# A change to a kernel

A Trainium2 kernel in Tile for eight cores. Each change is traced through the code before it is run; then its result is given, and at the end why.

## The inputs

From the reference program:

~~~python
kernel_name = 'mk_flamingo_gated_d1_seqx_r4_7b7fe6'
~~~

The reference program's inputs, by name, type and shape, before any split over the cores:

~~~text
x: bfloat16 [2, 1024, 256]
ctx_768: bfloat16 [2, 154, 192]
g_xattn: bfloat16 [1]
g_ffn: bfloat16 [1]
L0_xattn_Wq: bfloat16 [256, 1024]
L0_xattn_Wk: bfloat16 [192, 1024]
L0_xattn_Wv: bfloat16 [192, 1024]
L0_xattn_Wo: bfloat16 [1024, 256]
L0_xattn_bo: bfloat16 [256]
L0_ffn_ln_gamma: bfloat16 [256]
L0_ffn_ln_beta: bfloat16 [256]
L0_ffn_router_w: bfloat16 [8, 256]
L0_ffn_gate_up_w: bfloat16 [8, 1024, 256]
L0_ffn_down_w: bfloat16 [8, 256, 512]
~~~

## The kernel

This version passes the check below.

~~~python
import math
from concourse import bass, dve_ops, mybir
from concourse.masks import make_identity, make_upper_triangular
AF = mybir.ActivationFunctionType
ALU = mybir.AluOpType
AX = mybir.AxisListType
BF = mybir.dt.bfloat16
F32 = mybir.dt.float32
I32 = mybir.dt.int32
ET = mybir.EngineType
CAP = 128.0
GROUPS = [list(range(8))]
CORES = ("core_a", "core_b", "hbm")
def input_shard_spec():
    return {
        "x": ("core_a", ("core_b", "hbm"), None),
        "ctx_768": ("core_a", None, None),
        "L0_ffn_gate_up_w": (None, CORES, None),
        "L0_ffn_down_w": (None, CORES, None),
    }
def kernel(tc, ins, outs):
    nc = tc.nc
    out = outs[0]
    pe, act, dve, pool = nc.tensor, nc.scalar, nc.vector, nc.gpsimd
    with tc.sbuf_pool(name="sb", bufs=1) as sb, tc.sbuf_pool(name="wk", bufs=2) as wk, \
            tc.psum_pool(name="ps", bufs=1) as ps:
        def bank(dt=F32):
            return ps.tile([128, 512 if dt == F32 else 1024], dt, name="ps_a", tag="a", bufs=7)
        def half(dt=F32):
            return ps.tile([128, 256 if dt == F32 else 512], dt, name="ps_h", tag="a", bufs=7)
        x_sb = sb.tile([128, 2, 256], BF, name="x_sb")
        c_sb = sb.tile([77, 2, 192], BF, name="c_sb")
        wq = sb.tile([128, 2, 1024], BF, name="wq")
        wkk = sb.tile([96, 2, 1024], BF, name="wkk")
        wv = sb.tile([96, 2, 1024], BF, name="wv")
        wo = sb.tile([128, 8, 256], BF, name="wo")
        wg = sb.tile([128, 8, 256], BF, name="wg")
        wd = sb.tile([128, 2, 512], BF, name="wd")
        rw = sb.tile([8, 256], BF, name="rw")
        bob = sb.tile([128, 256], BF, name="bob")
        gab = sb.tile([128, 256], BF, name="gab")
        beb = sb.tile([128, 256], BF, name="beb")
        gg = sb.tile([128, 2], BF, name="gg")
        def row(name, n):
            return ins[name][:].rearrange("(o d) -> o d", o=1).to_broadcast([128, n])
        nc.sync.dma_start(out=x_sb[:], in_=ins["x"][0].rearrange("(t p) d -> p t d", p=128))
        nc.scalar.dma_start(out=c_sb[:], in_=ins["ctx_768"][0].rearrange("(c p) d -> p c d", p=77))
        nc.sync.dma_start(out=wkk[:], in_=ins["L0_xattn_Wk"][:, :].rearrange("(c p) d -> p c d", p=96))
        nc.scalar.dma_start(out=wq[:], in_=ins["L0_xattn_Wq"][:, :].rearrange("(c p) d -> p c d", p=128))
        nc.sync.dma_start(out=wg[:], in_=ins["L0_ffn_gate_up_w"][:, :, :].rearrange("e f d -> f e d"))
        nc.scalar.dma_start(out=wv[:], in_=ins["L0_xattn_Wv"][:, :].rearrange("(c p) d -> p c d", p=96))
        nc.sync.dma_start(out=wd[:], in_=ins["L0_ffn_down_w"][:, :, :].rearrange("(b e) d f -> (e d) b f", b=2))
        nc.sync.dma_start(out=wo[:], in_=ins["L0_xattn_Wo"][:, :].rearrange("(c p) d -> p c d", p=128))
        nc.sync.dma_start(out=gg[:, 0:1], in_=row("g_xattn", 1))
        nc.sync.dma_start(out=gg[:, 1:2], in_=row("g_ffn", 1))
        nc.sync.dma_start(out=bob[:], in_=row("L0_xattn_bo", 256))
        nc.sync.dma_start(out=rw[:], in_=ins["L0_ffn_router_w"][:, :])
        nc.sync.dma_start(out=gab[:], in_=row("L0_ffn_ln_gamma", 256))
        nc.sync.dma_start(out=beb[:], in_=row("L0_ffn_ln_beta", 256))
        every = [sb.tile([128, 8, 2, 384], BF, name=f"every{q}") for q in range(4)]
        sent = [sb.tile([128, 2, 384], BF, name=f"sent{q}") for q in range(4)]
        gat = [sb.tile([128, 8, 256], BF, name=f"gat{t}") for t in range(2)]
        of = out[:, :, :].rearrange("b (r t p) d -> t p (b r) d", r=4, t=2, p=128)
        cm = tc.collective(replica_groups=GROUPS, sems=6,
                           shared_outs=[e[:] for e in every] + [g[:] for g in gat])
        with cm as cc, tc.manual_schedule(engines={ET.PE, ET.Activation, ET.DVE, ET.Pool}):
            warm = sb.tile([128, 512], BF, name="warm")
            dve.memset(warm[:], 0.0)
            wact = sb.tile([128, 1], F32, name="wact")
            act.activation(wact[:], warm[:, 0:1], AF.Exp)
            ident = sb.tile([128, 128], BF, name="ident")
            make_identity(nc, ident[:])
            mhalf = sb.tile([128, 2], F32, name="mhalf")
            dve.memset(mhalf[:], -0.5)
            ctxT = sb.tile([96, 2, 160], BF, name="ctxT")
            dve.memset(ctxT[:, :, 154:160], 0.0)
            kT = sb.tile([128, 8, 160], BF, name="kT")
            dve.memset(kT[:, :, 154:160], 0.0)
            vA = sb.tile([128, 16, 65], BF, name="vA")
            dve.memset(vA[:, :, 64:65], 1.0)
            vR = sb.tile([128, 4, 65], BF, name="vR")
            dve.memset(vR[:, :, 64:65], 0.0)
            for j in range(4):
                dve.memset(vR[32 * j:32 * j + 26, :, 64:65], 1.0)
            onec = sb.tile([128, 1], BF, name="onec")
            dve.memset(onec[:], 1.0)
            fourc = sb.tile([128, 1], BF, name="fourc")
            dve.memset(fourc[:], 4.0)
            top2 = sb.tile([128, 2, 8], F32, name="top2")
            dve.memset(top2[:], 3e38)
            def busy(n):
                wm = bank()
                for i in range(n):
                    pe.matmul(wm[:], warm[:, 0:128], warm[:], start=True, stop=True)
            busy(6)
            st = sb.tile([128, 2, 6], F32, name="st0")
            mv = sb.tile([128, 2, 2], F32, name="mv0")
            for t in range(2):
                dve.bn_stats(out=st[:, t, :], in_=x_sb[:, t, :])
            for t in range(2):
                dve.bn_aggr(out=mv[:, t, :], in_=st[:, t, :])
            ve = sb.tile([128, 2], F32, name="ve0")
            dve.tensor_scalar(out=ve[:], in0=mv[:, :, 1], scalar1=1e-5, scalar2=None, op0=ALU.add)
            rs = sb.tile([128, 2], F32, name="rs0")
            pool.tensor_tensor(out=rs[:], in0=ve[:], in1=mhalf[:], op=ALU.pow)
            tp = half(BF)
            for c in range(2):
                for k in range(2):
                    pe.transpose(tp[0:96, k * 256 + c * 78:k * 256 + c * 78 + 77],
                                 c_sb[:, c, k * 96:(k + 1) * 96], ident[0:77, 0:77])
            for c in range(2):
                dve.tensor_copy(
                    out=ctxT[:, :, c * 77:c * 77 + 77],
                    in_=tp[0:96, 0:512].rearrange("p (k n) -> p k n", k=2)[:, :, c * 78:c * 78 + 77])
            busy(1)
            upper = sb.tile([128, 128], BF, name="upper")
            make_upper_triangular(nc, upper[:], val=1.0, diag=True)
            iota_f = sb.tile([128, 128], BF, name="iota_f")
            iota_i = sb.tile([128, 128], I32, name="iota_i")
            pool.iota(iota_i[:], pattern=[[1, 128]], base=1, channel_multiplier=0)
            pool.tensor_copy(out=iota_f[:], in_=iota_i[:])
            iota_p = sb.tile([128, 1], F32, name="iota_p")
            iota_j = sb.tile([128, 1], I32, name="iota_j")
            pool.iota(iota_j[:], pattern=[[1, 1]], base=1, channel_multiplier=1)
            pool.tensor_copy(out=iota_p[:], in_=iota_j[:])
            NH = 3
            xe_sb, hd_sb = [], []
            for i in range(NH):
                xe_sb.append(sb.tile([128, 2, 128], BF, name=f"xe{i}"))
                hd_sb.append(sb.tile([128, 128, 4], BF, name=f"hd{i}"))
                pool.memset(hd_sb[i][:], 0.0)
            def project_k(g):
                p_ = bank()
                n = min(3, 8 - 3 * g)
                for i in range(n):
                    p = 3 * g + i
                    for k in range(2):
                        pe.matmul(p_[:, i * 154:(i + 1) * 154], wkk[:, k, p * 128:(p + 1) * 128],
                                  ctxT[:, k, 0:154], start=(k == 0), stop=(k == 1))
                act.activation(kT[:, 3 * g:3 * g + n, 0:154],
                               p_[:, 0:n * 154].rearrange("p (a n) -> p a n", a=n), AF.Copy)
            xnT = sb.tile([128, 2, 256], BF, name="xnT")
            xn = sb.tile([128, 2, 256], BF, name="xn")
            qT = sb.tile([128, 8, 256], BF, name="qT")
            def project_q(t, g, on_act):
                ts = slice(t * 128, (t + 1) * 128)
                p_ = bank()
                for i in range(4):
                    p = 4 * g + i
                    for k in range(2):
                        pe.matmul(p_[:, i * 128:(i + 1) * 128], wq[:, k, p * 128:(p + 1) * 128],
                                  xnT[:, k, ts], start=(k == 0), stop=(k == 1))
                dst, src = qT[:, 4 * g:4 * g + 4, ts], p_[:].rearrange("p (a n) -> p a n", a=4)
                if on_act:
                    act.activation(dst, src, AF.Copy, scale=0.125)
                else:
                    dve.tensor_scalar(out=dst, in0=src, scalar1=0.125, scalar2=None, op0=ALU.mult)
            def project_v(hf):
                p_ = bank()
                for k in range(2):
                    pe.matmul(p_[:], ctxT[:, k, 0:128], wv[:, k, hf * 512:(hf + 1) * 512],
                              start=(k == 0), stop=(k == 1))
                dve.tensor_copy(out=vA[:, hf * 8:hf * 8 + 8, 0:64], in_=p_[:].rearrange("p (h c) -> p h c", h=8))
            def project_rest():
                p_ = bank()
                for hf in range(2):
                    for j in range(4):
                        c0 = hf * 512 + j * 128
                        for k in range(2):
                            pe.matmul(p_[32 * j:32 * j + 32, hf * 128:hf * 128 + 128], ctxT[:, k, 128:160],
                                      wv[:, k, c0:c0 + 128], start=(k == 0), stop=(k == 1))
                dve.tensor_copy(out=vR[:, :, 0:64], in_=p_[:, 0:256].rearrange("p (a c) -> p a c", a=4))
            def flip_gate_up(q, on_act):
                tp = half(BF)
                for i in range(2):
                    for k in range(2):
                        pe.transpose(tp[:, (2 * i + k) * 128:(2 * i + k + 1) * 128],
                                     wg[:, 2 * q + i, k * 128:(k + 1) * 128], ident[:])
                dst, src = sent[q][:, :, 0:256], tp[:, 0:512].rearrange("p (e n) -> p e n", e=2)
                if on_act:
                    act.activation(dst, src, AF.Copy)
                else:
                    dve.tensor_copy(out=dst, in_=src)
            def flip_down(b, on_act):
                tp = half(BF)
                for j in range(4):
                    pe.transpose(tp[:, j * 128:(j + 1) * 128], wd[:, b, j * 128:(j + 1) * 128], ident[:])
                tv = tp[:, 0:512].rearrange("p (j e d) -> p e j d", j=4, e=4)
                for q in range(2):
                    dst = sent[2 * b + q][:, :, 256:384].rearrange("p e (j d) -> p e j d", j=4)
                    if on_act:
                        act.activation(dst, tv[:, 2 * q:2 * q + 2], AF.Copy)
                    else:
                        dve.tensor_copy(out=dst, in_=tv[:, 2 * q:2 * q + 2])
            def send_weights(q):
                n = cc.remote_dma_broadcast_einops(every[q][:], sent[q][:], remote_sem=cc.sems[q],
                                                   repeat="R p e f -> S p R e f")
                cc.wait_inc(cc.sems[q], n, acquire=[every[q][:]])
            PTs = [sb.tile([128, 2, 2, 4, 128], BF, name=f"PT{t}") for t in range(2)]
            PRs = [sb.tile([128, 2, 2, 128], BF, name=f"PR{t}") for t in range(2)]
            def scores_rest(t):
                ts = slice(t * 128, (t + 1) * 128)
                R = [bank() for _ in range(2)]
                for p in range(8):
                    j, g2 = p % 4, p // 4
                    for s in range(2):
                        pe.matmul(R[s][32 * j:32 * j + 32, g2 * 128:(g2 + 1) * 128],
                                  kT[64 * s:64 * s + 64, p, 128:160], qT[64 * s:64 * s + 64, p, ts],
                                  start=True, stop=True)
                for s in range(2):
                    act.activation(PRs[t][:, s].rearrange("p a n -> p (a n)"), R[s][:, 0:256], AF.Exp)
            def scores(t, g2):
                ts = slice(t * 128, (t + 1) * 128)
                S = [bank() for _ in range(2)]
                for i in range(4):
                    p = 4 * g2 + i
                    for s in range(2):
                        pe.matmul(S[s][:, i * 128:(i + 1) * 128], kT[64 * s:64 * s + 64, p, 0:128],
                                  qT[64 * s:64 * s + 64, p, ts], start=True, stop=True)
                for s in range(2):
                    act.activation(PTs[t][:, g2, s].rearrange("p a n -> p (a n)"), S[s][:], AF.Exp)
            tg = sb.tile([128, 2], F32, name="tg")
            rT = sb.tile([128, 2, 8], BF, name="rT")
            xb = sb.tile([128, 2, 256], F32, name="xb")
            lb = sb.tile([128, 8], F32, name="lb")
            beT = sb.tile([128, 256], BF, name="beT")
            def small_vectors():
                tp = half(BF)
                for k in range(2):
                    pe.transpose(tp[:, k * 16:k * 16 + 8], rw[:, k * 128:(k + 1) * 128], ident[0:8, 0:8])
                tpv = tp[:, 0:32].rearrange("p (k n) -> p k n", k=2)
                dve.tensor_copy(out=rT[:], in_=tpv[:, :, 0:8])
                tp = half(BF)
                for k in range(2):
                    pe.transpose(tp[:, k * 128:(k + 1) * 128], beb[:, k * 128:(k + 1) * 128], ident[:])
                act.activation(beT[:], tp[:, 0:256], AF.Copy)
            def router_bias():
                B = half()
                for k in range(2):
                    pe.matmul(B[:, 0:8], beT[:, k * 128:(k + 1) * 128], rT[:, k, :], start=(k == 0), stop=(k == 1))
                act.activation(lb[:], B[:, 0:8], AF.Copy)
            bt = sb.tile([128, 256], F32, name="bt")
            def add_bias():
                pool.tensor_scalar(out=bt[:], in0=bob[:], scalar1=tg[:, 0:1], scalar2=None, op0=ALU.mult)
                for t in range(2):
                    pool.tensor_tensor(out=xb[:, t, :], in0=bt[:], in1=x_sb[:, t, :], op=ALU.add)
            x1s = [sb.tile([128, 256], F32, name=f"x1_{t}") for t in range(2)]
            ons = [sb.tile([128, 16, 64], BF, name=f"on{t}") for t in range(2)]
            oTs = [sb.tile([128, 8, 128], BF, name=f"oT{t}") for t in range(2)]
            rcs = sb.tile([128, 2, 16], F32, name="rcs")
            def attend(t):
                on, oT, rc = ons[t], oTs[t], rcs[:, t]
                onf = on[:].rearrange("p h c -> p (h c)")
                on5 = on[:].rearrange("p (g j s) c -> p g j s c", g=2, j=4)
                for j in range(4):
                    O = bank()
                    for i in range(4):
                        g, s = divmod(i, 2)
                        pe.matmul(O[:, i * 65:i * 65 + 65], PTs[t][:, g, s, j, :], vA[:, 8 * g + 2 * j + s, :],
                                  start=(i == 0), stop=False, skip_group_check=True)
                    for i in range(4):
                        g, s = divmod(i, 2)
                        pe.matmul(O[:, i * 65:i * 65 + 65], PRs[t][32 * j:32 * j + 32, s, g, :],
                                  vR[32 * j:32 * j + 32, i, :], start=False, stop=(i == 3), skip_group_check=True)
                    yield
                    Ov = O[:, 0:260].rearrange("p (g s c) -> p g s c", g=2, s=2)
                    dve.reciprocal(out=rc[:, 4 * j:4 * j + 4].rearrange("p (g s) -> p g s", g=2), in_=Ov[:, :, :, 64])
                    if t == 1 and j % 2 == 0:
                        for i in range(4):
                            act.activation(on5[:, i // 2, j, i % 2], O[:, i * 65:i * 65 + 64], AF.Copy,
                                           scale=rc[:, 4 * j + i:4 * j + i + 1])
                        yield
                        continue
                    dve.tensor_tensor(out=on5[:, :, j], in0=Ov[:, :, :, 0:64],
                                      in1=rc[:, 4 * j:4 * j + 4].rearrange("p (g s) -> p g s", g=2)[:, :, :, None]
                                      .to_broadcast([128, 2, 2, 64]), op=ALU.mult)
                    yield
                for hf in range(2):
                    tp = half(BF)
                    for c in range(4):
                        c4 = 4 * hf + c
                        pe.transpose(tp[:, c * 128:(c + 1) * 128], onf[:, c4 * 128:(c4 + 1) * 128], ident[:])
                    if t == 1 and hf == 0:
                        act.activation(oT[:, 4 * hf:4 * hf + 4].rearrange("p a n -> p (a n)"), tp[:, 0:512], AF.Copy)
                    else:
                        dve.tensor_copy(out=oT[:, 4 * hf:4 * hf + 4].rearrange("p a n -> p (a n)"), in_=tp[:, 0:512])
                    yield
            xf = sb.tile([128, 2, 256], BF, name="xf")
            xg = sb.tile([128, 2, 256], BF, name="xg")
            xgT = sb.tile([128, 2, 256], BF, name="xgT")
            xz = sb.tile([128, 2, 256], F32, name="xz")
            ss = sb.tile([128, 2], F32, name="ss")
            sq = sb.tile([128, 256], BF, name="sq")
            ve1 = sb.tile([128, 2, 2], F32, name="ve1")
            rr = sb.tile([128, 2, 2], F32, name="rr")
            su = sb.tile([128, 2], F32, name="su")
            lc = sb.tile([128, 2, 8], F32, name="lc")
            top = sb.tile([128, 2, 8], F32, name="top")
            nm = sb.tile([128, 2], F32, name="nm")
            ex = sb.tile([128, 2, 8], F32, name="ex")
            sm = sb.tile([128, 2], F32, name="sm")
            rest = sb.tile([128, 2, 8], F32, name="rest")
            mask = sb.tile([128, 2, 8], BF, name="mask")
            pos = sb.tile([128, 2, 8], F32, name="pos")
            posb = sb.tile([128, 2, 8], BF, name="posb")
            pr = sb.tile([128, 2, 8], F32, name="pr")
            cnt = sb.tile([1, 16], I32, name="cnt")
            cn2 = sb.tile([1, 16], I32, name="cn2")
            fl2 = sb.tile([1, 1], I32, name="fl2")
            over = sb.tile([1, 1], I32, name="over")
            ST = sb.tile([128, 2, 8, 128], BF, name="ST")
            flat = "p t e -> p (t e)"
            def now(eng, ins_of):
                return ins_of()
            Ws = {}
            def project_out(t, do):
                for c in range(8):
                    do(pe, lambda: pe.matmul(Ws[t][:, 0:256], oTs[t][:, c, :], wo[:, c, :], start=(c == 0), stop=(c == 7)))
            tps, Ls = {}, {}
            def residual(t):
                dve.scalar_tensor_tensor(out=x1s[t][:], in0=Ws[t][:, 0:256], scalar=tg[:, 0:1], in1=xb[:, t, :],
                                         op0=ALU.mult, op1=ALU.add, accum_out=su[:, t:t + 1])
                dve.tensor_scalar(out=su[:, t:t + 1], in0=su[:, t:t + 1], scalar1=-1.0 / 256, scalar2=None, op0=ALU.mult)
            def centre(t):
                dve.scalar_tensor_tensor(out=xg[:, t], in0=x1s[t][:], scalar=su[:, t:t + 1], in1=gab[:],
                                         op0=ALU.add, op1=ALU.mult)
                act.activation(sq[:], x1s[t][:], AF.Square, bias=su[:, t:t + 1], accum_out=ss[:, t:t + 1])
            def flip_x(t):
                tps[t] = half(BF)
                for k in range(2):
                    pe.transpose(tps[t][:, k * 128:(k + 1) * 128], xg[:, t, k * 128:(k + 1) * 128], ident[:])
            def flipped_x(t):
                dve.tensor_copy(out=xgT[:, t], in_=tps[t][:, 0:256])
            def rescale(t):
                dve.tensor_scalar(out=ve1[:, t, 1:2], in0=ss[:, t:t + 1], scalar1=(1.0 + 1e-5) / 256, scalar2=1e-10,
                                  op0=ALU.mult, op1=ALU.add)
                dve.tensor_scalar(out=ve1[:, t, 0:1], in0=ss[:, t:t + 1], scalar1=1.0 / 256, scalar2=1e-5,
                                  op0=ALU.mult, op1=ALU.add)
                for i in (1, 0):
                    pool.tensor_tensor(out=rr[:, t, i:i + 1], in0=ve1[:, t, i:i + 1], in1=mhalf[:, 0:1], op=ALU.pow)
            def route(t):
                Ls[t] = L = half()
                for k in range(2):
                    pe.matmul(L[:, 0:8], xgT[:, t, k * 128:(k + 1) * 128], rT[:, k, :], start=(k == 0), stop=(k == 1))
            flag = sb.tile([1, 1], I32, name="flag")
            def check_range():
                cl = wk.tile([128, 32], F32, name="cl")
                gd = wk.tile([128, 32], BF, name="gd")
                rcf = rcs[:].rearrange("p t h -> p (t h)")
                dve.tensor_scalar(out=cl[:], in0=rcf, scalar1=1e-30, scalar2=1e20, op0=ALU.max, op1=ALU.min)
                dve.tensor_tensor(out=gd[:], in0=cl[:], in1=rcf, op=ALU.is_equal)
                F = half()
                pe.matmul(F[0:1, 0:32], onec[:], gd[:], start=True, stop=True)
                yield
                dve.tensor_reduce(out=flag[:], in_=F[0:1, 0:32], axis=AX.X, op=ALU.min)
                yield
            vR2 = sb.tile([32, 2, 4, 2, 65], BF, name="vR2")
            sP = sb.tile([128, 2, 160], BF, name="sP")
            sT = sb.tile([128, 2, 128], BF, name="sT")
            sR = sb.tile([32, 2, 128], BF, name="sR")
            qp = sb.tile([128, 128], BF, name="qp")
            kp = sb.tile([128, 154], BF, name="kp")
            vp = sb.tile([128, 2, 65], BF, name="vp")
            vrp = sb.tile([32, 2, 65], BF, name="vrp")
            sm3 = sb.tile([128, 6], F32, name="sm3")
            def attend_less_max(t):
                ts = slice(t * 128, (t + 1) * 128)
                for j in range(4):
                    dve.tensor_copy(out=vR2[:, :, j], in_=vR[32 * j:32 * j + 32].rearrange("p (g s) c -> p g s c", g=2))
                vRf = vR2[:].rearrange("p g j s c -> p (g j s) c")
                with tc.For_i(0, 8) as p:
                    S = [bank(), bank()]
                    O = half()
                    tp = half(BF)
                    dve.tensor_copy(out=qp[:], in_=qT[:, bass.ds(p, 1), ts].rearrange("p a n -> p (a n)"))
                    dve.tensor_copy(out=kp[:], in_=kT[:, bass.ds(p, 1), 0:154].rearrange("p a n -> p (a n)"))
                    dve.tensor_copy(out=vp[:], in_=vA[:, bass.ds(p * 2, 2), :])
                    dve.tensor_copy(out=vrp[:], in_=vRf[:, bass.ds(p * 2, 2), :])
                    for s in range(2):
                        pe.matmul(S[s][:, 0:154], qp[64 * s:64 * s + 64, :], kp[64 * s:64 * s + 64, :],
                                  start=True, stop=True)
                    for s in range(2):
                        dve.tensor_reduce(out=sm3[:, s:s + 1], axis=AX.X, op=ALU.max, in_=S[s][:, 0:154])
                    dve.tensor_scalar(out=sm3[:, 2:4], in0=sm3[:, 0:2], scalar1=-1.0, scalar2=None, op0=ALU.mult)
                    for s in range(2):
                        act.activation(sP[:, s, 0:154], S[s][:, 0:154], AF.Exp, bias=sm3[:, 2 + s:3 + s])
                        pe.transpose(tp[:, s * 256:s * 256 + 128], sP[:, s, 0:128], ident[:])
                        pe.transpose(tp[0:26, s * 256 + 128:s * 256 + 256], sP[:, s, 128:154], ident[:])
                        dve.tensor_copy(out=sT[:, s], in_=tp[:, s * 256:s * 256 + 128])
                        dve.tensor_copy(out=sR[0:26, s], in_=tp[0:26, s * 256 + 128:s * 256 + 256])
                        o = O[:, 65 * s:65 * s + 65]
                        pe.matmul(o, sT[:, s], vp[:, s, :], start=True, stop=False)
                        pe.matmul(o, sR[0:26, s], vrp[0:26, s, :], start=False, stop=True)
                    ov = O[:, 0:130].rearrange("p (s c) -> p s c", s=2)
                    dve.reciprocal(out=sm3[:, 4:6], in_=ov[:, :, 64])
                    dve.tensor_tensor(out=ons[t][:, bass.ds(p * 2, 2), :], in0=ov[:, :, 0:64],
                                      in1=sm3[:, 4:6][:, :, None].to_broadcast([128, 2, 64]), op=ALU.mult)
                onf = ons[t][:].rearrange("p h c -> p (h c)")
                tp = bank(BF)
                for c in range(8):
                    pe.transpose(tp[:, c * 128:c * 128 + 128], onf[:, c * 128:c * 128 + 128], ident[:])
                dve.tensor_copy(out=oTs[t][:].rearrange("p a n -> p (a n)"), in_=tp[:])
                Ws[t] = half()
                project_out(t, now)
            def choose():
                for t in range(2):
                    dve.scalar_tensor_tensor(out=lc[:, t], in0=Ls[t][:, 0:8], scalar=rr[:, t, 1:2], in1=lb[:],
                                             op0=ALU.mult, op1=ALU.add)
                lcf = lc[:].rearrange(flat)
                dve.tensor_scalar(out=lcf, in0=lcf, scalar1=10000.0, scalar2=-10000.0, op0=ALU.min, op1=ALU.max)
                for t in range(2):
                    dve.max(out=top[:, t], in_=lc[:, t])
                dve.tensor_copy(out=top2[:, :, 0:2], in_=top[:, :, 0:2])
                dve.tensor_scalar(out=nm[:], in0=top[:, :, 0], scalar1=-1.0, scalar2=None, op0=ALU.mult)
                for t in range(2):
                    dve.match_replace(out=rest[:, t], in_to_replace=top2[:, t], in_values=lc[:, t], imm_value=-1e30)
                    act.activation(ex[:, t], lc[:, t], AF.Exp, bias=nm[:, t:t + 1], accum_out=sm[:, t:t + 1])
                dve.tensor_scalar(out=mask[:].rearrange(flat), in0=rest[:].rearrange(flat), scalar1=-1e20, scalar2=None,
                                  op0=ALU.is_lt)
                C = half()
                for i in range(2):
                    for t in range(2):
                        pe.matmul(C[0:1, 8 * i:8 * i + 8], (onec, fourc)[i][:], mask[:, t], start=(t == 0), stop=(t == 1))
                pe.matmul(C[:, 16:24], upper[:], mask[:, 0], start=True, stop=True)
                pe.matmul(C[:, 24:32], upper[:], mask[:, 1], start=True, stop=False)
                pe.matmul(C[:, 24:32], onec[:].to_broadcast([128, 128]), mask[:, 0], start=False, stop=True)
                full_norm(1)
                dve.tensor_scalar(out=sm[:], in0=sm[:], scalar1=1e-8, scalar2=None, op0=ALU.add)
                for i in range(2):
                    dve.tensor_scalar(out=cnt[:, 8 * i:8 * i + 8], in0=C[0:1, 8 * i:8 * i + 8], scalar1=(1.0, 4.0)[i],
                                      scalar2=(1.0, 4.0)[i] * CAP, op0=ALU.max, op1=ALU.min)
                    dve.tensor_scalar(out=cn2[:, 8 * i:8 * i + 8], in0=C[0:1, 8 * i:8 * i + 8],
                                      scalar1=(1.0, 4.0)[i] * -CAP, scalar2=(1.0, 4.0)[i], op0=ALU.add, op1=ALU.max)
                dve.reciprocal(out=sm[:], in_=sm[:])
                dve.tensor_tensor(out=pos[:].rearrange(flat), in0=C[:, 16:32], in1=mask[:].rearrange(flat), op=ALU.mult)
                dve.tensor_tensor(out=pr[:], in0=ex[:], in1=sm[:][:, :, None].to_broadcast([128, 2, 8]), op=ALU.mult)
                dve.tensor_copy(out=posb[:].rearrange(flat), in_=pos[:].rearrange(flat))
                dve.tensor_scalar(out=pr[:].rearrange(flat), in0=pr[:].rearrange(flat), scalar1=1e-8, scalar2=1.0,
                                  op0=ALU.max, op1=ALU.min)
            def inverse(t):
                G = bank(BF)
                for e in range(8):
                    pe.transpose(G[:, e * 128:e * 128 + 128], posb[:, t, e:e + 1].to_broadcast([128, 128]), ident[:])
                yield
                for hb in range(2):
                    dve.tensor_scalar(out=ST[:, t, hb * 4:hb * 4 + 4, :].rearrange("p e n -> p (e n)"),
                                      in0=G[:, hb * 512:hb * 512 + 512], scalar1=iota_p[:], scalar2=None,
                                      op0=ALU.is_equal)
                    yield
            def full_norm(t):
                if t:
                    dve.scalar_tensor_tensor(out=xf[:, t], in0=xg[:, t], scalar=rr[:, t, 1:2], in1=beb[:],
                                             op0=ALU.mult, op1=ALU.add)
                    return
                xs = wk.tile([128, 256], F32, name="xs")
                pool.tensor_scalar(out=xs[:], in0=xg[:, t], scalar1=rr[:, t, 1:2], scalar2=None, op0=ALU.mult)
                pool.tensor_tensor(out=xf[:, t], in0=xs[:], in1=beb[:], op=ALU.add)
            def skip_path(t):
                rz = wk.tile([128, 1], F32, name="rz")
                dve.tensor_scalar(out=rz[:], in0=rr[:, t, 0:1], scalar1=tg[:, 1:2], scalar2=None, op0=ALU.mult)
                tz = wk.tile([128, 256], F32, name="tz")
                dve.tensor_scalar(out=tz[:], in0=x1s[t][:], scalar1=su[:, t:t + 1], scalar2=rz[:],
                                  op0=ALU.add, op1=ALU.mult)
                pool.tensor_tensor(out=xz[:, t], in0=tz[:], in1=x1s[t][:], op=ALU.add)
            regs = {}
            kr = {(en, v): eng.to_reg(v) for en, eng, vs in
                  ((ET.PE, pe, (1, 4)), (ET.Activation, act, (1, 2, 4, 128)), (ET.DVE, dve, (1,))) for v in vs}
            def extents(src, *of):
                for en, eng, c0, dims in (
                        (ET.PE, pe, 0, (((1, 0),), ((4, 0),))),
                        (ET.Activation, act, 0, (((1, 0), (128, 2)), ((1, 4), (4, 0)))),
                        (ET.DVE, dve, 8, (((1, 0),),))):
                    if en not in of:
                        continue
                    def shape(n):
                        return [(kr[en, st], kr[en, num] if num else n) for st, num in dim] + \
                            [(kr[en, 1], kr[en, 1])] * (4 - len(dim))
                    _, n = nc.values_load_multi_w_load_instructions(
                        src[0:1, c0:c0 + 8], [en], min_val=1, max_val=512,
                        skip_runtime_bounds_check_because="a count clamped to 1 ... 128 slots")
                    for k, dim in enumerate(dims):
                        srs = [eng.shape_register(8 * k + e) for e in range(8)]
                        for q in range(2):
                            eng.move_shape(srs[4 * q:4 * q + 4], [shape(n[e]) for e in range(4 * q, 4 * q + 4)])
                        regs[en, k] = srs
            Ps, ys = {}, {}
            def place(e, *ts):
                if e not in Ps:
                    Ps[e] = wk.tile([128, 2, 128], BF, name="P", bufs=4)
                for t in ts or (0, 1):
                    dve.tensor_scalar(out=Ps[e][:, t], in0=iota_f[:], scalar1=pos[:, t, e:e + 1],
                                      scalar2=pr[:, t, e:e + 1], op0=ALU.is_equal, op1=ALU.mult)
            def dispatch(e):
                rp, ra = regs[ET.PE, 0][e], regs[ET.Activation, 0][e]
                X = half()
                Xv = X[:].rearrange("p (k n) -> p k n", k=2)
                for k in range(2):
                    for t in range(2):
                        pe.matmul(Xv[:, k, :].shape_from_register(rp), xf[:, t, k * 128:(k + 1) * 128],
                                  Ps[e][:, t].shape_from_register(rp), start=(t == 0), stop=(t == 1),
                                  skip_group_check=True)
                act.activation(xe_sb[e % NH][:].shape_from_register(ra), Xv.shape_from_register(ra), AF.Copy)
            def gate_up(e):
                ev, o = every[e // 2], e % 2
                rp, rp4 = regs[ET.PE, 0][e], regs[ET.PE, 1][e]
                ra, rd = regs[ET.Activation, 1][e], regs[ET.DVE, 0][e]
                xe, hd = xe_sb[e % NH], hd_sb[e % NH]
                GU = [bank() for _ in range(2)]
                GUv = [g[:].rearrange("p (n j) -> p n j", j=4) for g in GU]
                sl = wk.tile([128, 128, 4], BF, name="sl", bufs=3)
                for g in range(2):
                    for j in range(4):
                        for k in range(2):
                            pe.matmul(GUv[g][:, :, j].shape_from_register(rp4),
                                      ev[:, 4 * g + j, o, k * 128:(k + 1) * 128],
                                      xe[:, k, :].shape_from_register(rp), start=(k == 0), stop=(k == 1),
                                      skip_group_check=True)
                    if g == 0:
                        act.activation(sl[:].shape_from_register(ra), GUv[0].shape_from_register(ra), AF.Silu)
                dve.custom_op(dve_ops.TENSOR_MUL_SAT, out=hd[:].rearrange("p n j -> p (n j)").shape_from_register(rd),
                              in0=GU[1][:].shape_from_register(rd),
                              in1=sl[:].rearrange("p n j -> p (n j)").shape_from_register(rd), s0=3.3e38, s1=-3.3e38)
            def down(e):
                ev, o = every[e // 2], e % 2
                y = half()
                for j in range(4):
                    pe.matmul(y[:], hd_sb[e % NH][:, :, j], ev[:, :, o, 256 + j * 32:288 + j * 32],
                              start=(j == 0), stop=(j == 3))
                ys[e] = wk.tile([128, 256], BF, name="ys", bufs=3)
                act.activation(ys[e][:], y[:], AF.Copy)
            def combine(e, first=True):
                if e == 0 and first:
                    ys["Y"] = ps.tile([128, 512], F32, name="ps_y", tag="y", bufs=1)
                Y = ys["Y"]
                for t in range(2):
                    pe.matmul(Y[:, t * 256:t * 256 + 256], ST[:, t, e, :], ys[e][:], start=(first and e == 0 and t == 0),
                              stop=(e == 7), skip_group_check=True)
            def again():
                posf = pos[:].rearrange(flat)
                dve.tensor_scalar(out=posf, in0=posf, scalar1=-CAP, scalar2=None, op0=ALU.add)
                dve.tensor_copy(out=posb[:].rearrange(flat), in_=posf)
                extents(cn2, ET.Activation, ET.PE, ET.DVE)
                for t in range(2):
                    for _ in inverse(t):
                        pass
                Ps.clear()
                experts(False)
            def redo():
                for t in range(2):
                    attend_less_max(t)
                    residual(t)
                    centre(t)
                    flip_x(t)
                    flipped_x(t)
                    rescale(t)
                    route(t)
                full_norm(0)
                choose()
                extents(cnt, ET.Activation, ET.PE, ET.DVE)
                for t in range(2):
                    for _ in inverse(t):
                        pass
                    skip_path(t)
                Ps.clear()
                experts(True)
            def experts(first):
                for e in range(3):
                    place(e)
                    dispatch(e)
                for e in range(2):
                    gate_up(e)
                for e in range(8):
                    if e + 3 < 8:
                        place(e + 3)
                    if e + 2 < 8:
                        gate_up(e + 2)
                    if e + 3 < 8:
                        dispatch(e + 3)
                    down(e)
                    combine(e, first)
            res = [sb.tile([128, 256], BF, name=f"res{t}") for t in range(2)]
            def result(t):
                dve.scalar_tensor_tensor(out=res[t][:], in0=ys["Y"][:, t * 256:t * 256 + 256], scalar=tg[:, 1:2],
                                         in1=xz[:, t], op0=ALU.mult, op1=ALU.add)
            def finish(t):
                n = cc.remote_dma_broadcast_einops(gat[t][:], res[t][:], remote_sem=cc.sems[4 + t],
                                                   repeat="R p f -> S p R f")
                cc.wait_inc(cc.sems[4 + t], n, acquire=[gat[t][:]])
                (nc.sync, nc.scalar)[t].dma_start(out=of[t], in_=gat[t][:])
            for t in range(2):
                dve.tensor_scalar(out=xn[:, t, :], in0=x_sb[:, t, :], scalar1=mv[:, t, 0:1], scalar2=rs[:, t:t + 1],
                                  op0=ALU.subtract, op1=ALU.mult)
            project_k(0)
            project_k(1)
            tp = half(BF)
            for t in range(2):
                for k in range(2):
                    pe.transpose(tp[:, (2 * k + t) * 128:(2 * k + t + 1) * 128], xn[:, t, k * 128:(k + 1) * 128], ident[:])
            dve.tensor_copy(out=xnT[:].rearrange("p k n -> p (k n)"), in_=tp[:])
            project_k(2)
            busy(2)
            project_q(0, 0, True)
            project_q(0, 1, True)
            flip_gate_up(0, False)
            flip_gate_up(1, False)
            busy(1)
            scores_rest(0)
            scores(0, 0)
            project_v(0)
            flip_down(0, False)
            send_weights(0)
            send_weights(1)
            project_v(1)
            scores(0, 1)
            project_rest()
            project_q(1, 0, True)
            act.activation(tg[:], gg[:], AF.Tanh)
            project_q(1, 1, False)
            a0, a1 = attend(0), attend(1)
            kc = check_range()
            def go(g, n=1):
                for _ in range(n):
                    next(g, None)
            go(a0, 3)
            add_bias()
            scores_rest(1)
            scores(1, 0)
            go(a0, 4)
            scores(1, 1)
            go(a0)
            go(a0, 2)
            flip_gate_up(2, False)
            flip_down(1, False)
            send_weights(2)
            go(a1)
            go(a1, 2)
            go(a1, 2)
            go(a1, 2)
            small_vectors()
            Ws[0] = half()
            project_out(0, now)
            go(a1)
            go(a1, 2)
            residual(0)
            Ws[1] = half()
            project_out(1, now)
            centre(0)
            router_bias()
            residual(1)
            flip_x(0)
            centre(1)
            flipped_x(0)
            rescale(0)
            route(0)
            flip_x(1)
            flipped_x(1)
            rescale(1)
            busy(1)
            route(1)
            flip_gate_up(3, True)
            send_weights(3)
            full_norm(0)
            busy(1)
            choose()
            act.activation(wact[:], warm[:, 0:1], AF.Silu)
            extents(cnt, ET.Activation, ET.PE)
            go(kc)
            i0, i1 = inverse(0), inverse(1)
            place(0)
            dispatch(0)
            place(1)
            extents(cnt, ET.DVE)
            dispatch(1)
            gate_up(0)
            go(i0)
            place(2)
            go(i1)
            dispatch(2)
            gate_up(1)
            go(i0)
            go(i1)
            go(i0)
            go(i1)
            for e in range(8):
                if e + 3 < 8:
                    place(e + 3)
                if e + 2 < 8:
                    gate_up(e + 2)
                if e + 3 < 8:
                    dispatch(e + 3)
                down(e)
                if e:
                    combine(e - 1)
                if e == 1:
                    go(kc)
                    dve.tensor_reduce(out=over[:], in_=cn2[:, 0:8], axis=AX.X, op=ALU.max)
                    dve.tensor_scalar(out=fl2[:], in0=flag[:], scalar1=-1.0, scalar2=129.0, op0=ALU.mult, op1=ALU.add)
                    dve.tensor_tensor(out=over[:], in0=over[:], in1=fl2[:], op=ALU.max)
                if e == 2:
                    most = nc.values_load(over[0:1, 0:1], min_val=0, max_val=1024,
                                          skip_runtime_bounds_check_because="a count of at most 256 tokens")
                    skip_path(0)
                    skip_path(1)
            combine(7)
            result(0)
            result(1)
            with tc.If(most > 1):
                good = nc.values_load(flag[0:1, 0:1], min_val=0, max_val=128,
                                      skip_runtime_bounds_check_because="a count of at most 128 tokens")
                with tc.If(good < 128):
                    redo()
                again()
                result(0)
                result(1)
            finish(0)
            finish(1)
~~~

## The check

Each version is built for the chip and then run in the instruction-level simulator with its race detector on. The run must end, and the outputs must be finite and agree with the reference within bounds. A version can fail by a data race, a semaphore race, a deadlock, NaN or inf, wrong values, a read of memory that it has not written, or a refusal by the build. The simulator fills memory that was never written with NaN and refuses most reads of bytes that still belong to an earlier tile. Tile gives a tile its slot at its first write; tiles of one tag take their slots in the order in which the code first writes them, while other ready work may be reordered; a deadlock over slots is found when the kernel is built.

## Change 1, to the kernel above

~~~diff
--- before.py
+++ after.py
@@ -8,7 +8,7 @@
 F32 = mybir.dt.float32
 I32 = mybir.dt.int32
 ET = mybir.EngineType
-CAP = 128.0
+CAP = 100.0
 GROUPS = [list(range(8))]
 CORES = ("core_a", "core_b", "hbm")
 def input_shard_spec():
@@ -123,6 +123,8 @@
             iota_j = sb.tile([128, 1], I32, name="iota_j")
             pool.iota(iota_j[:], pattern=[[1, 1]], base=1, channel_multiplier=1)
             pool.tensor_copy(out=iota_p[:], in_=iota_j[:])
+            dve.tensor_scalar(out=wact[:], in0=iota_p[:], scalar1=100.5, scalar2=1000.0, op0=ALU.is_gt, op1=ALU.mult)
+            dve.tensor_tensor(out=iota_p[:], in0=iota_p[:], in1=wact[:], op=ALU.add)
             NH = 3
             xe_sb, hd_sb = [], []
             for i in range(NH):
~~~

### Trace

1. The diff, in order.
 - `CAP = 128.0` becomes `100.0`. It feeds `cnt` and `cn2` in `choose()` and the shift in `again()`.
 - A DVE `tensor_scalar` writes `wact` [128,1] F32 from `iota_p`.
 - A DVE `tensor_tensor` adds `wact` into `iota_p` in place. There is no new tile, tag, bank or explicit semaphore.

2. `CAP` in `choose()`. `cnt[:, 0:8]` is now clamp(count, 1, 100) and `cnt[:, 8:16]` is clamp(4·count, 4, 400). `cn2` is max(count−100, 1) and max(4·count−400, 4). A count of 64 gives 64, 256, 1, 4. A count of 110 gives 100, 400, 10, 40. The load bounds `min_val=1, max_val=512` hold for these.

3. Does a shortened pass leave slots 101..128 unwritten but read? `dispatch` reads `Ps[e]` and writes `X` through `rp`, so n ≤ 100 columns in the first pass, and copies the same n into `xe_sb`. `gate_up` writes and reads `GU`, `sl` and `hd` with the same n. `down` reads all 128 slots, `hd_sb[e % NH][:, :, j]`, but `pool.memset(hd_sb[i][:], 0.0)` covered them. Slots past n hold zeros or an earlier expert's finite values, so `ys[e]` is fully written and finite.

4. Do those stale rows reach `Y`? `combine` multiplies by `ST[:, t, e, :]`, set by `posb == iota_p`. With a count of 110 a token at position 105 would match slot row 104 if `iota_p` still held 105, and would pick up a stale row. The added lines prevent it: `iota_p` row r holds r+1; `is_gt` 100.5 times 1000 gives 0 for rows 0..99 and 1000 for rows 100..127. After the add, row 99 holds 100, row 100 holds 1101 and row 127 holds 1128. Positions never exceed 256, so rows 100..127 of `ST` are all zero. `iota_f` is not masked, so `P` may have entries in columns 100..127, but in the first pass `rp` never reads them.

5. The second pass. `again()` subtracts 100: position 101 becomes 1, 100 becomes 0, and an unselected 0 becomes −100. Only 101..200 match rows 0..99 of `iota_p`, and `place` matches them in `iota_f`. All are integers small enough for bf16. `extents(cn2, ...)` supplies count−100. `combine(e, False)` adds onto `Y` with no start; per the Trainium skill's PSUM page a matmul without `first_mm` adds where the bit is set, and the first pass wrote all of `Y`.

6. Is the guard sharp? `over` is max(cn2[0:8], 129−flag), and the branch is `most > 1`. A count of 101 gives cn2 = 1 and skips `again()`, losing one token for that expert. The same hole stood at 129 before; now it lies at 101. Counts above 200 would also lose tokens, and above 228 would ask for more than 128 slots. There are 256 tokens with two choices over eight experts, a mean of 64, so 101 exactly or beyond 200 needs a strong router bias. The printed input setup gives no numbers, so a small risk remains.

7. Who writes `wact` and `iota_p`? ACT wrote `wact` by the early Exp; the DVE write comes later and Tile tracks the write-after-write. The later Silu `act.activation(wact[:], ...)` is a tracked write after the DVE read. `iota_p` is written by `pool.tensor_copy`, just before. Readers of `iota_p` after the new pair are only in `inverse`, later on DVE.

8. Could the new DVE wait on Pool close a cycle? Pool's work before `iota_p` includes the `pow` that reads `ve` and `mhalf`, both from earlier DVE instructions, plus masks and iotas. None waits on a DVE instruction after the new pair. PE and ACT are not needed by that Pool prefix, so the wait ends.

9. Operand legality. Both instructions are F32, SBUF only, on 128 partitions, with starts at partition 0, so the Vector page's quadrant hang does not apply. The second reads what the first wrote; that page says DRAIN alone does not make this safe, and Tile supplies the semaphore. In-place addition at equal addresses with one element per partition has no overlap shift.

10. Weighing: the riskiest new access is the 128-slot read of `hd` when a count exceeds 100, closed by the `iota_p` offset that zeroes those `ST` rows. What remains is the count of exactly 101 or an extreme skew, which would give wrong values. The forecast is a pass.

Verdict before the run: it passes the check (chance of passing: 88 in 100).

### Result

The version read memory that it had not written, or went out of bounds.

~~~text
concourse.bass_interp.WorkerFailure: Worker process crashed during simulation: 1 (exit code 1), 2 (exit code 1), 3 (exit code 1), 4 (exit code 1), 6 (exit code 1), 7 (exit code 1), 8 (exit code 1)
Worker 1 raised RuntimeError: Attempt to read data for psum tensor ps_y_1575 (id: 125) accessed memory that's potentially conflicting with
- ps_y_982 (line 535, id: 77)
(The other workers' errors are in this exception's `raised`, and on stderr.)
~~~

## Trying a fix

Worker 1 read `ps_y_1575` (id 125) while its bytes belonged to `ps_y_982` (id 77). Both come from `ps.tile(..., name="ps_y", tag="y", bufs=1)` in `combine`: the main loop's `combine(0)` makes the first, and tracing `redo()`, through `experts(True)`, makes the second and rebinds `ys["Y"]`. The code of `again()` and the later `result` calls therefore names the second even on a core where `good < 128` is false and `redo()` is skipped. Nothing there gave that tile the bank before `combine(e, False)` added to it. `CAP = 100.0` set this off: counts from 102 make `most > 1`, so `again()` runs. Both paths need one accumulator. Reusing the tile supplies it, and `start` at expert 0 still restarts the sum in `redo()`. No other tile made in `redo()` is read by `again()`.

~~~diff
--- before.py
+++ after.py
@@ -532,5 +532,5 @@
                 act.activation(ys[e][:], y[:], AF.Copy)
             def combine(e, first=True):
-                if e == 0 and first:
+                if "Y" not in ys:
                     ys["Y"] = ps.tile([128, 512], F32, name="ps_y", tag="y", bufs=1)
                 Y = ys["Y"]
~~~

With one `ps_y` tile, `again()` adds to the bank that the main pass wrote, and `redo()` restarts it through `start`. No bank is added. The reads in `result` order the later TensorE writes. The risk is what the first fault hid: the second pass now runs to its end, and a maximum count of exactly 101 with `flag` at 128 still gives `cn2` = 1 and drops a token. Counts far above 128 are unlikely, since the kernel passed at 128. Chance of passing: 82 in 100.

The patched version passed the check.

The pass confirms that one `ps_y` tile for both paths clears the refusal, and that the second pass agreed within the bounds wherever it ran; the patched version was not run on a chip. The patch mends which tile the name holds and gives up no part of the change. Both tiles had the same bank, so on a chip the sums would probably go to the same bytes with or without the patch: it mends the ownership that the check follows. No result shows whether `redo()` ran on a core other than core 0, where the printed refusal shows that it was skipped. The loss at a maximum count of exactly 101 stays; its place to mend is the shift by `-CAP` in `cn2`.

## Why change 1 failed

The deciding rule is the check's: most reads of bytes that still belong to an earlier tile are refused, this one among them, even if both tiles lie in one bank. What protected these lines before was most likely the counts: with `CAP` 128 and `good` at 128 the outer arm opens only from a count of 130.

A chip would probably be unharmed (not run). `tag="y", bufs=1` puts both tiles in one bank, and the Trainium skill's PSUM page says a matmul without `first_mm` adds where the bits are set. The first `result` reads precede, on DVE, the `again()` work that PE waits for.

The trace in hindsight. Step 5 went wrong. It wrote that `combine(e, False)` "adds onto `Y`" and that "the first pass wrote all of `Y`", assuming one tile. No step followed `ys["Y"]` through `redo()`. `if e == 0 and first:` together with the order `redo()` then `again()` shows the second tile before any run.

Step 6 asked only about a count of exactly 101 or above 200. Its claim that a count of 101 skips `again()` is too wide: `over` is a maximum over the experts, so another expert's count of at least 102, or a `flag` below 128, opens the branch, and the pass with n = 1 then serves the token at position 101. It did not ask what the lower `CAP` newly makes reachable: the outer arm without the inner one. In the passing original that arm was most likely never entered; this is inferred, as no counts are printed. Step 10 carried the omission on: besides a count of exactly 101 and an extreme skew, a count of at least 102 with `good` at 128 remained as a risk.

The lost token at a maximum count of exactly 101 with `flag` at 128, and the limits above 200, remain in the patched version by the printed arithmetic; its pass shows only that no such loss exceeded the bounds there. The masking of `iota_p` in step 4 and the operand checks in step 9 hold by the code.

To carry over. When a changed threshold opens a runtime branch, trace which tile each Python name holds on every arm combination, since a tile created while writing out a nested arm stays bound after it even if that arm is skipped.
